# A change to a kernel

A Trainium2 kernel in Tile for eight cores. Each change is traced through the code before it is run; then its result is given, and at the end why.

## The inputs

From the reference program:

~~~python
kernel_name = 'mk_seq_preln_d1_jaxref_r4_f66671'
~~~

The reference program's inputs, by name, type and shape, before any split over the cores:

~~~text
L0_attn_x: bfloat16 [2, 2048, 256]
L0_attn_Wq: bfloat16 [256, 256]
L0_attn_bq: bfloat16 [256]
L0_attn_Wk: bfloat16 [256, 256]
L0_attn_bk: bfloat16 [256]
L0_attn_Wv: bfloat16 [256, 256]
L0_attn_bv: bfloat16 [256]
L0_attn_Wo: bfloat16 [256, 256]
L0_attn_bo: bfloat16 [256]
L0_ffn_w_gate: bfloat16 [704, 256]
L0_ffn_w_up: bfloat16 [704, 256]
L0_ffn_w_down: bfloat16 [256, 704]
~~~

## The kernel

This version passes the check below.

~~~python
import math
import numpy as np
import ml_dtypes
import concourse.bass as bass
import concourse.tile as tile
from concourse import mybir
from concourse.libnrt import get_dma_mask_from_physical, logical_to_physical_core_id
BF = mybir.dt.bfloat16
F32 = mybir.dt.float32
I32 = mybir.dt.int32
I16 = mybir.dt.int16
OP = mybir.AluOpType
AF = mybir.ActivationFunctionType
AX = mybir.AxisListType
POOL = mybir.EngineType.Pool
T = 2048
D = 256
NB = 4
GROUP8 = [list(range(8))]
def input_shard_spec():
    return {
        "L0_attn_x": ("core_a", None, None),
        "L0_attn_Wq": (("core_b", "hbm"), None),
        "L0_attn_Wk": (("core_b", "hbm"), None),
        "L0_attn_Wv": (("core_b", "hbm"), None),
        "L0_attn_bq": (("core_b", "hbm"),),
        "L0_attn_bk": (("core_b", "hbm"),),
        "L0_attn_bv": (("core_b", "hbm"),),
        "L0_ffn_w_gate": (("core_a", "core_b", "hbm"), None),
        "L0_ffn_w_up": (("core_a", "core_b", "hbm"), None),
        "L0_ffn_w_down": (("core_a", "core_b", "hbm"), None),
    }
def _consts():
    bf = ml_dtypes.bfloat16
    ident = np.eye(128, dtype=np.float32)
    perm = np.zeros((128, 128), np.float32)
    fold = np.zeros((128, 128), np.float32)
    for h in range(4):
        for r in range(16):
            perm[h * 16 + r, 32 * h + r] = 1.0
            if r < 8:
                perm[h * 16 + r + 8, 32 * h + 16 + r] = -1.0
            else:
                perm[h * 16 + r - 8, 32 * h + 16 + r] = 1.0
            fold[32 * h + r, 32 * h + r] = 1.0
            fold[32 * h + 16 + r, 32 * h + r] = 1.0
    hb = np.zeros((128, 4), np.float32)
    for i in range(64):
        hb[i, i // 16] = 1.0 / 16
    cb = np.concatenate([ident, perm, fold, hb], axis=1).astype(bf)
    pos = np.arange(1, T + 1, dtype=np.float64)
    theta = 2500.0 ** (-2.0 * np.arange(8) / 16)
    rope = np.zeros((128, T), np.float64)
    for h in range(4):
        for r in range(16):
            rope[32 * h + r] = np.cos(pos * theta[r % 8])
            rope[32 * h + 16 + r] = np.sin(pos * theta[r % 8])
    g = -4 * 0.55 * np.sqrt(2 * np.log(pos)) / 3
    cf = np.zeros((128, 20), np.float32)
    cf[:, :16] = g.reshape(16, 128).T
    cf[16::32, 16] = 1.0
    cf[:, 17] = -0.5
    return cb, rope.astype(bf), cf
def kernel(tc, ins, outs):
    nc = tc.nc
    out = outs[0]
    x = ins["L0_attn_x"]
    cb_np, rope_np, cf_np = _consts()
    cb_d = nc.inline_tensor(cb_np, name="cb")
    rope_d = nc.inline_tensor(rope_np, name="rope")
    cf_d = nc.inline_tensor(cf_np, name="cf")
    pid = nc.sync.partition_id()
    tok0 = (pid & 3) * 128
    with (
        tc.sbuf_pool(name="const", bufs=1) as cp,
        tc.sbuf_pool(name="work", bufs=2) as wp,
        tc.sbuf_pool(name="pp", bufs=4) as pp,
        tc.psum_pool(name="psS", bufs=2) as psS,
        tc.psum_pool(name="psO", bufs=1) as psO,
        tc.psum_pool(name="psM", bufs=2) as psM,
    ):
        cb = cp.tile([128, 388], BF, name="cb_s")
        rope = cp.tile([128, T], BF, name="rope_s")
        cf = cp.tile([128, 20], F32, name="cf_s")
        xt = [cp.tile([128, 4, D], BF, name=f"xt{j}") for j in range(NB)]
        xres = cp.tile([128, NB, D], BF, name="xres")
        wnat = cp.tile([64, 3, D], BF, name="wnat")
        brow = cp.tile([1, 128], BF, name="brow")
        bcol = cp.tile([64, 2], BF, name="bcol")
        bo_r = cp.tile([1, D], BF, name="bo_r")
        wo_n = cp.tile([128, 2, 256], BF, name="wo_n")
        wo_p = cp.tile([128, 2, 512], BF, name="wo_p")
        wt = cp.tile([128, 688], BF, name="wt")
        ones = cp.tile([128, 128], BF, name="ones")
        ct = cp.tile([128, 16, 128], BF, name="ct")
        vx = [cp.tile([128, 4, 4, 32], BF, name=f"vx{j}") for j in range(NB)]
        qT = [cp.tile([128, 512], BF, name=f"qT{j}") for j in range(NB)]
        kT = [cp.tile([128, 512], BF, name=f"kT{j}") for j in range(NB)]
        yall = [cp.tile([128, 4, 128], BF, name=f"yall{j}") for j in range(NB)]
        oall = [cp.tile([128, 8, D], BF, name=f"oall{j}") for j in range(NB)]
        wall = cp.tile([128, 8, 608], BF, name="wall")
        piece = cp.tile([128, 608], BF, name="piece")
        ident = cb[:, 0:128]
        perm = cb[0:64, 128:256]
        fold = cb[:, 256:384]
        hb = cb[0:64, 384:388]
        nhalf = cf[:, 17:18]
        def xblk(j):
            return x[0, j * 512 : (j + 1) * 512, :].rearrange("(t p) f -> p t f", p=128)
        nc.sync.dma_start(out=xt[0][:], in_=xblk(0))
        nc.scalar.dma_start(out=cb[:], in_=cb_d[:])
        for i, n in enumerate(("q", "k", "v")):
            nc.scalar.dma_start(out=wnat[:, i, :], in_=ins[f"L0_attn_W{n}"][:, :])
        nc.sync.dma_start(out=rope[:, 0:512], in_=rope_d[:, 0:512])
        nc.sync.dma_start(out=cf[:], in_=cf_d[:])
        for i, n in enumerate(("q", "k")):
            nc.scalar.dma_start(
                out=bcol[:, i : i + 1], in_=ins[f"L0_attn_b{n}"][:].rearrange("(p o) -> p o", o=1)
            )
        nc.sync.dma_start(out=brow[:, 0:64], in_=ins["L0_attn_bv"][:].rearrange("(o p) -> o p", o=1))
        nc.sync.dma_start(out=brow[:, 64:128], in_=ins["L0_attn_bq"][:].rearrange("(o p) -> o p", o=1))
        nc.sync.dma_start(out=xt[1][:], in_=xblk(1))
        nc.vector.memset(wt[64:128, 0:512], 0.0)
        nc.sync.dma_start(out=wt[0:88, 0:256], in_=ins["L0_ffn_w_gate"][:, :])
        nc.sync.dma_start(out=wt[0:88, 256:512], in_=ins["L0_ffn_w_up"][:, :])
        nc.sync.dma_start(
            out=wt[:, 512:688], in_=ins["L0_ffn_w_down"][:, :].rearrange("r (c k) -> (r c) k", c=4)
        )
        nc.sync.dma_start(out=rope[:, 512:T], in_=rope_d[:, 512:T])
        nc.sync.dma_start(out=xt[2][:], in_=xblk(2))
        nc.sync.dma_start(out=xt[3][:], in_=xblk(3))
        nc.sync.dma_start(
            out=wo_n[:], in_=ins["L0_attn_Wo"][:, :].rearrange("(a p) f -> p a f", p=128)
        )
        nc.sync.dma_start(out=bo_r[:], in_=ins["L0_attn_bo"][:].rearrange("(o p) -> o p", o=1))
        for j in range(NB):
            nc.sync.dma_start(out=xres[:, j, :], in_=x[0, bass.ds(tok0 + j * 512, 128), :])
        nc.vector.memset(ones[:], 1.0)
        nc.gpsimd.memset(ct[:], 0.0)
        for j in range(NB):
            nc.gpsimd.memset(vx[j][:], 0.0)
            nc.gpsimd.memset(oall[j][:], 0.0)
        nc.gpsimd.memset(wo_p[:], 0.0)
        with tc.collective(
            replica_groups=GROUP8,
            shared_outs=[wall[:], *[t[:] for t in yall], *[t[:] for t in oall]],
            sems=1 + 2 * NB,
        ) as cc:
            wsem, ysem, osem = cc.sems[0], cc.sems[1 : 1 + NB], cc.sems[1 + NB :]
            wqk = cp.tile([128, 2, 2, 128], BF, name="wqk")
            wvq = cp.tile([128, 2, 128], BF, name="wvq")
            p1 = psM.tile([128, 2, 2, 128], F32, name="m")
            for i in range(2):
                for kt in range(2):
                    nc.tensor.matmul(
                        p1[:, i, kt, :], lhsT=wnat[:, i, kt * 128 : kt * 128 + 128], rhs=perm,
                        start=True, stop=True,
                    )
            nc.scalar.copy(out=wqk[:], in_=p1[:])
            p2 = psM.tile([128, 2, 2, 64], F32, name="m")
            for kt in range(2):
                for w, i in ((0, 2), (1, 0)):
                    nc.tensor.matmul(
                        p2[:, kt, w, :], lhsT=wnat[:, i, kt * 128 : kt * 128 + 128],
                        rhs=ident[0:64, 0:64], start=True, stop=True,
                    )
            nc.scalar.copy(out=wvq[:].rearrange("p k (w o) -> p k w o", w=2), in_=p2[:])
            kl1 = wp.tile([64, 1], F32, name="kl1")
            nc.vector.tensor_reduce(
                out=kl1[:], in_=wnat[:, 1, :], axis=AX.X, op=OP.add, apply_absolute_value=True
            )
            kab = wp.tile([64, 1], F32, name="kab")
            nc.vector.tensor_reduce(
                out=kab[:], in_=bcol[:, 1:2], axis=AX.X, op=OP.max, apply_absolute_value=True
            )
            kv = wp.tile([64, 1], BF, name="kv")
            nc.vector.scalar_tensor_tensor(
                out=kv[:], in0=kl1[:], scalar=1.2533 / 16, in1=kab[:], op0=OP.mult, op1=OP.add
            )
            p3 = psM.tile([128, 8], F32, name="m")
            for i in range(2):
                nc.tensor.matmul(p3[:, i : i + 1], lhsT=perm, rhs=bcol[:, i : i + 1], start=True, stop=True)
            nc.tensor.matmul(
                p3[:, 4:8], lhsT=kv[:, 0:1].to_broadcast([64, 128]), rhs=hb, start=True, stop=True
            )
            bext = cp.tile([128, 8], F32, name="bext")
            nc.vector.tensor_copy(out=bext[:, 0:2], in_=p3[:, 0:2])
            nc.vector.tensor_copy(out=bext[:, 4:8], in_=p3[:, 4:8])
            gk = cp.tile([128, 16, 4], F32, name="gk")
            nc.vector.tensor_tensor(
                out=gk[:],
                in0=cf[:, 0:16].unsqueeze(2).to_broadcast([128, 16, 4]),
                in1=bext[:, 4:8].unsqueeze(1).to_broadcast([128, 16, 4]),
                op=OP.mult,
            )
            def layernorm(src, n, xh, tag):
                st = wp.tile([128, n, 6], F32, name=f"st{tag}")
                mv = wp.tile([128, n, 2], F32, name=f"mv{tag}")
                for t in range(n):
                    nc.vector.bn_stats(out=st[:, t, :], in_=src[:, t, :])
                    nc.vector.bn_aggr(out=mv[:, t, :], in_=st[:, t, :])
                ve = wp.tile([128, n], F32, name=f"ve{tag}")
                nc.gpsimd.tensor_scalar(
                    out=ve[:], in0=mv[:, :, 1], scalar1=1e-5, scalar2=1.0, op0=OP.add, op1=OP.mult
                )
                rs = wp.tile([128, n], F32, name=f"rs{tag}")
                nc.gpsimd.tensor_tensor(
                    out=rs[:], in0=ve[:], in1=nhalf.to_broadcast([128, n]), op=OP.pow
                )
                for t in range(n):
                    nc.vector.tensor_scalar(
                        out=xh[:, t, :], in0=src[:, t, :], scalar1=mv[:, t, 0:1], scalar2=rs[:, t : t + 1],
                        op0=OP.subtract, op1=OP.mult,
                    )
            def project(j):
                xh = wp.tile([128, 4, D], BF, name="xh")
                layernorm(xt[j], 4, xh, "a")
                xT = wp.tile([128, 2, 512], BF, name="xT")
                pt = psM.tile([128, 2, 512], BF, name="m")
                for t in range(4):
                    for kt in range(2):
                        nc.tensor.transpose(
                            pt[:, kt, t * 128 : t * 128 + 128], xh[:, t, kt * 128 : kt * 128 + 128], ident
                        )
                if j == 0:
                    nc.scalar.copy(out=xT[:], in_=pt[:])
                else:
                    nc.vector.tensor_copy(out=xT[:], in_=pt[:])
                pv = psM.tile([128, 4, 128], F32, name="m")
                for t in range(4):
                    for kt in range(2):
                        nc.tensor.matmul(
                            pv[:, t, :], lhsT=xT[:, kt, t * 128 : t * 128 + 128], rhs=wvq[:, kt, :],
                            start=(kt == 0), stop=False,
                        )
                    nc.tensor.matmul(pv[:, t, :], lhsT=ones[0:1, :], rhs=brow[:], start=False, stop=True)
                nc.vector.tensor_copy(
                    out=vx[j][:, :, :, 0:16], in_=pv[:, :, 0:64].rearrange("p t (h d) -> p t h d", h=4)
                )
                qm = wp.tile([128, 4, 4], F32, name="qm")
                nc.vector.tensor_reduce(
                    out=qm[:], in_=pv[:, :, 64:128].rearrange("p t (h d) -> p t h d", h=4),
                    axis=AX.X, op=OP.max, apply_absolute_value=True,
                )
                nc.vector.tensor_tensor(
                    out=ct[:, 4 * j : 4 * j + 4, 16::32], in0=qm[:], in1=gk[:, 4 * j : 4 * j + 4, :], op=OP.mult
                )
                for i, dst in ((1, kT[j]), (0, qT[j])):
                    pq = psM.tile([128, 512], F32, name="m")
                    for kt in range(2):
                        nc.tensor.matmul(
                            pq[:], lhsT=wqk[:, i, kt, :], rhs=xT[:, kt, :], start=(kt == 0), stop=(kt == 1)
                        )
                    tr = wp.tile([128, 512], BF, name=f"tr{i}")
                    nc.vector.scalar_tensor_tensor(
                        out=tr[:], in0=pq[:], scalar=bext[:, i : i + 1], in1=rope[:, j * 512 : j * 512 + 512],
                        op0=OP.add, op1=OP.mult,
                    )
                    pf = psM.tile([128, 512], F32, name="m")
                    nc.tensor.matmul(pf[:], lhsT=fold, rhs=tr[:], start=True, stop=(i == 1))
                    if i == 0:
                        for t in range(4):
                            nc.tensor.matmul(
                                pf[:, t * 128 : t * 128 + 128], lhsT=ct[:, 4 * j + t, :], rhs=ident,
                                start=False, stop=(t == 3),
                            )
                        if j == 0:
                            nc.scalar.copy(out=dst[:], in_=pf[:])
                        else:
                            nc.vector.tensor_copy(out=dst[:], in_=pf[:])
                    else:
                        nc.vector.tensor_scalar(
                            out=dst[:], in0=pf[:], scalar1=cf[:, 16:17], scalar2=1.0, op0=OP.add, op1=OP.mult
                        )
            def attention(j):
                o = psO.tile([128, 512], F32, name="o")
                l = psO.tile([128, 512], F32, name="l")
                steps = [(kt, p) for kt in range(4 * j + 4) for p in range(2)]
                last = 4 * j + 3
                pend = []
                def scores(kt, p):
                    q0 = max(0, (kt - 4 * j) * 128)
                    s = psS.tile([128, 2, 512], F32, name="s")
                    for hh in range(2):
                        r = 32 * (2 * p + hh)
                        nc.tensor.matmul(
                            s[:, hh, q0:512],
                            lhsT=kT[kt // 4][r : r + 32, (kt % 4) * 128 : (kt % 4) * 128 + 128],
                            rhs=qT[j][r : r + 32, q0:512], start=True, stop=True, tile_position=(r, 0),
                        )
                    pr = pp.tile([128, 2, 512], BF, name="p")
                    nc.scalar.activation(out=pr[:, :, q0:512], in_=s[:, :, q0:512], func=AF.Exp, scale=0.25)
                    if kt >= 4 * j:
                        nc.gpsimd.affine_select(
                            out=pr[:, :, q0 : q0 + 128], in_=pr[:, :, q0 : q0 + 128],
                            pattern=[[0, 2], [1, 128]], compare_op=OP.is_ge, fill=0.0, base=0,
                            channel_multiplier=-1,
                        )
                    return kt, p, q0, pr
                def av(kt, p, q0, pr):
                    for dst, what in ((o, 0), (l, 1)):
                        for hh in range(2):
                            h = 2 * p + hh
                            r = 32 * h
                            lhsT = vx[kt // 4][:, kt % 4, h, :] if what == 0 else ones[:, 0:32]
                            nc.tensor.matmul(
                                dst[r : r + 32, q0:512], lhsT=lhsT, rhs=pr[:, hh, q0:512],
                                start=(kt == 0), stop=(kt == last), tile_position=(0, r),
                                skip_group_check=True,
                            )
                for st in steps:
                    pend.append(scores(*st))
                    if len(pend) > 2:
                        av(*pend.pop(0))
                for e in pend:
                    av(*e)
                rl = wp.tile([128, 512], F32, name="rl")
                nc.vector.reciprocal(out=rl[:], in_=l[:])
                yT = wp.tile([128, 512], BF, name="yT")
                nc.vector.tensor_tensor(out=yT[:], in0=o[:], in1=rl[:], op=OP.mult)
                return yT
            def targets(arm, ranks):
                res = []
                for r in ranks:
                    phys = logical_to_physical_core_id(arm.logical - arm.logical % 8 + r, arm.node_id_4)
                    res.append((phys % 8, get_dma_mask_from_physical(int(arm) % 128, phys)))
                return res
            def send_y(j, yT):
                for arm in tc.SwitchCoreId([POOL], n=128):
                    me = arm.logical % 8
                    b, g = me // 4, me % 4
                    tr = []
                    for s, (pnc, _) in enumerate(targets(arm, [4 * b + s for s in range(4)])):
                        tr.append(
                            bass.RemoteDMATransfer(
                                dma_engine_mask=0xF << (4 * ((s - g) % 4)),
                                src=yT[:, s * 128 : s * 128 + 128],
                                dst=bass.Dst(
                                    yall[j][:, g, :], rid=arm.pa.rid, pnc=pnc, write_sem=ysem[j].sem
                                ),
                            )
                        )
                    cc.remote_dma_fused(tr)
                cc.wait_inc(ysem[j], 16, acquire=[yall[j][:]])
            def send_o(j, ot):
                for arm in tc.SwitchCoreId([POOL], n=128):
                    me = arm.logical % 8
                    ((pnc, mask),) = targets(arm, [0])
                    cc.remote_dma(
                        oall[j][:, me, :], ot[:], remote_sem=osem[j], pid=pnc, routing_id=arm.pa.rid,
                        dma_engine_mask=mask,
                    )
                    if me == 0:
                        total = 0
                        for r in range(8):
                            pr = logical_to_physical_core_id(arm.logical + r, arm.node_id_4)
                            total += bin(get_dma_mask_from_physical(pr, int(arm) % 128)).count("1")
                        cc.wait_inc(osem[j], total, acquire=[oall[j][:]])
                for b in range(2):
                    eng = nc.sync
                    eng.dma_start(
                        out=out[b, j * 512 : j * 512 + 512, :].rearrange("(g p) f -> p g f", g=4),
                        in_=oall[j][:, 4 * b : 4 * b + 4, :],
                    )
            def quant_exact(src, nb, dst):
                v = src.rearrange("p (n e) -> p n e", e=16)
                am = wp.tile([128, nb], F32, name="wam")
                nc.vector.tensor_reduce(out=am[:], in_=v, axis=AX.X, op=OP.max, apply_absolute_value=True)
                sc = wp.tile([128, nb], F32, name="wsc")
                nc.vector.tensor_scalar(
                    out=sc[:], in0=am[:], scalar1=1.0 / 6, scalar2=1e-12, op0=OP.mult, op1=OP.max
                )
                inv = wp.tile([128, nb], F32, name="winv")
                nc.vector.reciprocal(out=inv[:], in_=sc[:])
                nc.vector.tensor_scalar(
                    out=inv[:], in0=inv[:], scalar1=1.0 - 2.0**-22, scalar2=None, op0=OP.mult
                )
                xn = wp.tile([128, nb, 16], F32, name="wxn")
                nc.vector.tensor_tensor(
                    out=xn[:], in0=v, in1=inv[:].unsqueeze(2).to_broadcast([128, nb, 16]), op=OP.mult
                )
                ex = wp.tile([128, nb, 16], F32, name="wex")
                nc.vector.tensor_single_scalar(
                    out=ex[:].bitcast(I32), in_=xn[:].bitcast(I32), scalar=0x7F800000, op=OP.bitwise_and
                )
                nc.vector.tensor_scalar(
                    out=ex[:], in0=ex[:], scalar1=1.0, scalar2=1.5 * 2.0**22, op0=OP.max, op1=OP.mult
                )
                nc.vector.tensor_tensor(out=xn[:], in0=xn[:], in1=ex[:], op=OP.add)
                nc.vector.tensor_tensor(out=xn[:], in0=xn[:], in1=ex[:], op=OP.subtract)
                nc.vector.tensor_tensor(
                    out=dst.rearrange("p (n e) -> p n e", e=16), in0=xn[:],
                    in1=sc[:].unsqueeze(2).to_broadcast([128, nb, 16]), op=OP.mult,
                )
            def quant(src, nb, dst, tag):
                v = src.rearrange("p (n e) -> p n e", e=16)
                am = wp.tile([128, nb], F32, name=f"am{tag}")
                nc.vector.tensor_reduce(out=am[:], in_=v, axis=AX.X, op=OP.max, apply_absolute_value=True)
                sc = wp.tile([128, nb], F32, name=f"sc{tag}")
                nc.vector.tensor_scalar(
                    out=sc[:], in0=am[:], scalar1=1.0 / 6, scalar2=1e-12, op0=OP.mult, op1=OP.max
                )
                inv = wp.tile([128, nb], F32, name=f"inv{tag}")
                nc.vector.reciprocal(out=inv[:], in_=sc[:])
                xn = wp.tile([128, nb, 16], BF, name=f"xn{tag}")
                nc.vector.tensor_tensor(
                    out=xn[:], in0=v, in1=inv[:].unsqueeze(2).to_broadcast([128, nb, 16]), op=OP.mult
                )
                ex = wp.tile([128, nb, 16], BF, name=f"ex{tag}")
                nc.vector.tensor_single_scalar(
                    out=ex[:].bitcast(I16), in_=xn[:].bitcast(I16), scalar=0x7F80, op=OP.bitwise_and
                )
                nc.vector.tensor_scalar(
                    out=ex[:], in0=ex[:], scalar1=1.0, scalar2=96.0, op0=OP.max, op1=OP.mult
                )
                nc.vector.tensor_tensor(out=xn[:], in0=xn[:], in1=ex[:], op=OP.add)
                nc.vector.tensor_tensor(out=xn[:], in0=xn[:], in1=ex[:], op=OP.subtract)
                nc.vector.tensor_tensor(
                    out=dst.rearrange("p (n e) -> p n e", e=16), in0=xn[:],
                    in1=sc[:].unsqueeze(2).to_broadcast([128, nb, 16]), op=OP.mult,
                )
            def ffn_weights():
                wq = cp.tile([128, 688], BF, name="wq")
                quant_exact(wt[:], 43, wq[:])
                pt = psM.tile([128, 4, 128], BF, name="m")
                for i in range(4):
                    nc.tensor.transpose(pt[:, i, 0:88], wq[0:88, i * 128 : i * 128 + 128], ident[0:88, 0:88])
                nc.vector.tensor_copy(
                    out=piece[:, 0:352].rearrange("p (i o) -> p i o", i=4), in_=pt[:, :, 0:88]
                )
                pd = psM.tile([128, 2, 128], BF, name="m")
                for hf in range(2):
                    nc.tensor.transpose(pd[0:88, hf, :], wq[:, 512 + hf * 88 : 600 + hf * 88], ident)
                nc.gpsimd.memset(piece[64:128, 352:608], 0.0)
                for hf in range(2):
                    nc.vector.tensor_copy(
                        out=piece[0:88, 352 + hf * 128 : 480 + hf * 128].rearrange("p (c r) -> p c r", c=4),
                        in_=pd[0:88, hf, :].rearrange("p (r c) -> p c r", c=4),
                    )
                inc = cc.remote_dma_broadcast_einops(
                    wall[:], piece[:], remote_sem=wsem, repeat="R p f -> S p R f"
                )
                cc.wait_inc(wsem, inc, acquire=[wall[:]])
            woT = cp.tile([128, 4, D], BF, name="woT")
            def wo_prep():
                nc.gpsimd.tensor_copy(
                    out=wo_p[:].rearrange("p a (s d) -> p a s d", d=32)[:, :, :, 0:16],
                    in_=wo_n[:].rearrange("p a (s d) -> p a s d", d=16),
                )
                for s in range(4):
                    po = psM.tile([128, 2, 128], F32, name="m")
                    for a in range(2):
                        nc.tensor.matmul(
                            po[:, a, :], lhsT=wo_p[:, a, s * 128 : s * 128 + 128], rhs=ident, start=True, stop=True
                        )
                    nc.vector.tensor_copy(out=woT[:, s, :].rearrange("p (a o) -> p a o", a=2), in_=po[:])
            def ffn(j):
                po = psM.tile([128, D], F32, name="m")
                for s in range(4):
                    nc.tensor.matmul(po[:], lhsT=yall[j][:, s, :], rhs=woT[:, s, :], start=(s == 0), stop=False)
                nc.tensor.matmul(po[:], lhsT=ones[0:1, :], rhs=bo_r[:], start=False, stop=True)
                x1 = wp.tile([128, 1, D], F32, name="x1")
                nc.vector.tensor_tensor(out=x1[:, 0, :], in0=po[:], in1=xres[:, j, :], op=OP.add)
                x2 = wp.tile([128, 1, D], BF, name="x2")
                layernorm(x1, 1, x2, "b")
                x2q = wp.tile([128, D], BF, name="x2q")
                quant(x2[:, 0, :], 16, x2q[:], "x")
                pt = psM.tile([128, 2, 128], BF, name="m")
                for kt in range(2):
                    nc.tensor.transpose(pt[:, kt, :], x2q[:, kt * 128 : kt * 128 + 128], ident)
                x2T = wp.tile([128, 2, 128], BF, name="x2T")
                nc.vector.tensor_copy(out=x2T[:], in_=pt[:])
                h = wp.tile([128, 704], BF, name="h")
                for hf in range(2):
                    gu = []
                    for w in range(2):
                        pg = psM.tile([128, 4, 88], F32, name="m")
                        for kt in range(2):
                            o0 = w * 176 + kt * 88
                            nc.tensor.matmul(
                                pg[:], lhsT=x2T[:, kt, :], rhs=wall[:, 4 * hf : 4 * hf + 4, o0 : o0 + 88],
                                start=(kt == 0), stop=(kt == 1),
                            )
                        gu.append(pg[:].rearrange("p r i -> p (r i)"))
                    th = wp.tile([128, 352], F32, name="th")
                    nc.scalar.activation(out=th[:], in_=gu[0], func=AF.Tanh, scale=0.5)
                    u1 = wp.tile([128, 352], F32, name="u1")
                    nc.vector.scalar_tensor_tensor(
                        out=u1[:], in0=th[:], scalar=1.0, in1=gu[1], op0=OP.add, op1=OP.mult
                    )
                    nc.vector.scalar_tensor_tensor(
                        out=h[:, hf * 352 : hf * 352 + 352], in0=u1[:], scalar=0.5, in1=gu[0],
                        op0=OP.mult, op1=OP.mult,
                    )
                hq = wp.tile([128, 704], BF, name="hq")
                quant(h[:], 44, hq[:], "h")
                ph = psM.tile([128, 8, 128], BF, name="m")
                for r in range(8):
                    nc.tensor.transpose(ph[0:88, r, :], hq[:, r * 88 : r * 88 + 88], ident)
                hT = wp.tile([88, 8, 128], BF, name="hT")
                nc.vector.tensor_copy(out=hT[:], in_=ph[0:88, :, :])
                pd = psM.tile([128, 8, 32], F32, name="m")
                for t in range(8):
                    c, hf = t // 2, t % 2
                    o0 = 352 + hf * 128 + c * 32
                    nc.tensor.matmul(
                        pd[:], lhsT=hT[:, t, :], rhs=wall[0:88, :, o0 : o0 + 32], start=(t == 0), stop=(t == 7)
                    )
                ot = wp.tile([128, D], BF, name="ot")
                nc.vector.tensor_tensor(
                    out=ot[:], in0=x1[:, 0, :], in1=pd[:].rearrange("p r o -> p (r o)"), op=OP.add
                )
                send_o(j, ot)
            project(0)
            project(1)
            ffn_weights()
            wo_prep()
            for j in range(NB):
                yT = attention(j)
                send_y(j, yT)
                if j + 2 < NB:
                    project(j + 2)
                ffn(j)
~~~

## The check

Each version is built for the chip and then run in the instruction-level simulator with its race detector on. The run must end, and the outputs must be finite and agree with the reference within bounds. A version can fail by a data race, a semaphore race, a deadlock, NaN or inf, wrong values, a read of memory that it has not written, or a refusal by the build. The simulator fills memory that was never written with NaN and refuses most reads of bytes that still belong to an earlier tile. Tile gives a tile its slot at its first write; tiles of one tag take their slots in the order in which the code first writes them, while other ready work may be reordered; a deadlock over slots is found when the kernel is built.

## Change 1, to the kernel above

~~~diff
--- before.py
+++ after.py
@@ -16,6 +16,7 @@
 T = 2048
 D = 256
 NB = 4
+LAG = 3
 GROUP8 = [list(range(8))]
 def input_shard_spec():
     return {
@@ -47,7 +48,12 @@
     hb = np.zeros((128, 4), np.float32)
     for i in range(64):
         hb[i, i // 16] = 1.0 / 16
-    cb = np.concatenate([ident, perm, fold, hb], axis=1).astype(bf)
+    e0 = np.zeros((128, 128), np.float32)
+    e0[0] = 1.0
+    kk, qq = np.meshgrid(np.arange(128), np.arange(128), indexing="ij")
+    neg = np.where(kk > qq, -1e6, 0.0)
+    zer = np.zeros((128, 128), np.float32)
+    cb = np.concatenate([ident, perm, fold, e0, neg, zer, hb], axis=1).astype(bf)
     pos = np.arange(1, T + 1, dtype=np.float64)
     theta = 2500.0 ** (-2.0 * np.arange(8) / 16)
     rope = np.zeros((128, T), np.float64)
@@ -74,39 +80,42 @@
     with (
         tc.sbuf_pool(name="const", bufs=1) as cp,
         tc.sbuf_pool(name="work", bufs=2) as wp,
-        tc.sbuf_pool(name="pp", bufs=4) as pp,
+        tc.sbuf_pool(name="pp", bufs=6) as pp,
         tc.psum_pool(name="psS", bufs=2) as psS,
         tc.psum_pool(name="psO", bufs=1) as psO,
-        tc.psum_pool(name="psM", bufs=2) as psM,
+        tc.psum_pool(name="psM", bufs=3) as psM,
     ):
-        cb = cp.tile([128, 388], BF, name="cb_s")
+        cb = cp.tile([128, 772], BF, name="cb_s")
         rope = cp.tile([128, T], BF, name="rope_s")
         cf = cp.tile([128, 20], F32, name="cf_s")
         xt = [cp.tile([128, 4, D], BF, name=f"xt{j}") for j in range(NB)]
         xres = cp.tile([128, NB, D], BF, name="xres")
         wnat = cp.tile([64, 3, D], BF, name="wnat")
-        brow = cp.tile([1, 128], BF, name="brow")
+        brow = cp.tile([128, 128], BF, name="brow")
         bcol = cp.tile([64, 2], BF, name="bcol")
-        bo_r = cp.tile([1, D], BF, name="bo_r")
+        bo_r = cp.tile([128, D], BF, name="bo_r")
+        xrb = cp.tile([128, NB, D], F32, name="xrb")
         wo_n = cp.tile([128, 2, 256], BF, name="wo_n")
-        wo_p = cp.tile([128, 2, 512], BF, name="wo_p")
         wt = cp.tile([128, 688], BF, name="wt")
-        ones = cp.tile([128, 128], BF, name="ones")
         ct = cp.tile([128, 16, 128], BF, name="ct")
-        vx = [cp.tile([128, 4, 4, 32], BF, name=f"vx{j}") for j in range(NB)]
+        vx = [cp.tile([128, 4, 4, 17], BF, name=f"vx{j}") for j in range(NB)]
         qT = [cp.tile([128, 512], BF, name=f"qT{j}") for j in range(NB)]
         kT = [cp.tile([128, 512], BF, name=f"kT{j}") for j in range(NB)]
-        yall = [cp.tile([128, 4, 128], BF, name=f"yall{j}") for j in range(NB)]
+        yall = [cp.tile([128, D], BF, name=f"yall{j}") for j in range(NB)]
         oall = [cp.tile([128, 8, D], BF, name=f"oall{j}") for j in range(NB)]
         wall = cp.tile([128, 8, 608], BF, name="wall")
         piece = cp.tile([128, 608], BF, name="piece")
         ident = cb[:, 0:128]
         perm = cb[0:64, 128:256]
         fold = cb[:, 256:384]
-        hb = cb[0:64, 384:388]
+        e0 = cb[:, 384:512]
+        neg = cb[:, 512:640]
+        zer = cb[:, 640:768]
+        hb = cb[0:64, 768:772]
         nhalf = cf[:, 17:18]
         def xblk(j):
             return x[0, j * 512 : (j + 1) * 512, :].rearrange("(t p) f -> p t f", p=128)
+        nc.vector.memset(brow[:], 0.0)
         nc.sync.dma_start(out=xt[0][:], in_=xblk(0))
         nc.scalar.dma_start(out=cb[:], in_=cb_d[:])
         for i, n in enumerate(("q", "k", "v")):
@@ -117,8 +126,8 @@
             nc.scalar.dma_start(
                 out=bcol[:, i : i + 1], in_=ins[f"L0_attn_b{n}"][:].rearrange("(p o) -> p o", o=1)
             )
-        nc.sync.dma_start(out=brow[:, 0:64], in_=ins["L0_attn_bv"][:].rearrange("(o p) -> o p", o=1))
-        nc.sync.dma_start(out=brow[:, 64:128], in_=ins["L0_attn_bq"][:].rearrange("(o p) -> o p", o=1))
+        nc.sync.dma_start(out=brow[0:1, 0:64], in_=ins["L0_attn_bv"][:].rearrange("(o p) -> o p", o=1))
+        nc.sync.dma_start(out=brow[0:1, 64:128], in_=ins["L0_attn_bq"][:].rearrange("(o p) -> o p", o=1))
         nc.sync.dma_start(out=xt[1][:], in_=xblk(1))
         nc.vector.memset(wt[64:128, 0:512], 0.0)
         nc.sync.dma_start(out=wt[0:88, 0:256], in_=ins["L0_ffn_w_gate"][:, :])
@@ -132,15 +141,18 @@
         nc.sync.dma_start(
             out=wo_n[:], in_=ins["L0_attn_Wo"][:, :].rearrange("(a p) f -> p a f", p=128)
         )
-        nc.sync.dma_start(out=bo_r[:], in_=ins["L0_attn_bo"][:].rearrange("(o p) -> o p", o=1))
+        nc.sync.dma_start(
+            out=bo_r[:], in_=ins["L0_attn_bo"][:].rearrange("(o p) -> o p", o=1).to_broadcast([128, D])
+        )
         for j in range(NB):
             nc.sync.dma_start(out=xres[:, j, :], in_=x[0, bass.ds(tok0 + j * 512, 128), :])
-        nc.vector.memset(ones[:], 1.0)
-        nc.gpsimd.memset(ct[:], 0.0)
+        nc.gpsimd.memset(ct[:, 0:4, :], 0.0)
         for j in range(NB):
-            nc.gpsimd.memset(vx[j][:], 0.0)
-            nc.gpsimd.memset(oall[j][:], 0.0)
-        nc.gpsimd.memset(wo_p[:], 0.0)
+            nc.gpsimd.memset(vx[j][:], 1.0)
+        nc.gpsimd.memset(ct[:, 4:16, :], 0.0)
+        nc.gpsimd.tensor_tensor(
+            out=xrb[:], in0=xres[:], in1=bo_r[:].unsqueeze(1).to_broadcast([128, NB, D]), op=OP.add
+        )
         with tc.collective(
             replica_groups=GROUP8,
             shared_outs=[wall[:], *[t[:] for t in yall], *[t[:] for t in oall]],
@@ -233,7 +245,7 @@
                             pv[:, t, :], lhsT=xT[:, kt, t * 128 : t * 128 + 128], rhs=wvq[:, kt, :],
                             start=(kt == 0), stop=False,
                         )
-                    nc.tensor.matmul(pv[:, t, :], lhsT=ones[0:1, :], rhs=brow[:], start=False, stop=True)
+                    nc.tensor.matmul(pv[:, t, :], lhsT=e0, rhs=brow[:], start=False, stop=True)
                 nc.vector.tensor_copy(
                     out=vx[j][:, :, :, 0:16], in_=pv[:, :, 0:64].rearrange("p t (h d) -> p t h d", h=4)
                 )
@@ -272,60 +284,69 @@
                         nc.vector.tensor_scalar(
                             out=dst[:], in0=pf[:], scalar1=cf[:, 16:17], scalar2=1.0, op0=OP.add, op1=OP.mult
                         )
+            obank = {}
+            ybuf = {}
+            pend = []
+            def scores(j, kt, p):
+                q0 = max(0, (kt - 4 * j) * 128)
+                s = psS.tile([128, 2, 512], F32, name="s")
+                for hh in range(2):
+                    r = 32 * (2 * p + hh)
+                    nc.tensor.matmul(
+                        s[:, hh, q0:512],
+                        lhsT=kT[kt // 4][r : r + 32, (kt % 4) * 128 : (kt % 4) * 128 + 128],
+                        rhs=qT[j][r : r + 32, q0:512], start=True, stop=(kt < 4 * j), tile_position=(r, 0),
+                        skip_group_check=True,
+                    )
+                if kt >= 4 * j:
+                    for hh in range(2):
+                        nc.tensor.matmul(
+                            s[:, hh, q0 : q0 + 128], lhsT=ident, rhs=neg, start=False, stop=True,
+                            skip_group_check=True,
+                        )
+                pr = pp.tile([128, 2, 512], BF, name="p")
+                nc.scalar.activation(out=pr[:, :, q0:512], in_=s[:, :, q0:512], func=AF.Exp, scale=0.25)
+                pend.append((j, kt, p, pr))
+                if len(pend) > LAG:
+                    av()
+            def av():
+                j, kt, p, pr = pend.pop(0)
+                if kt == 0 and p == 0:
+                    obank[j] = psO.tile([128, 4, 4, 17], F32, name="o")
+                    nc.tensor.matmul(
+                        obank[j][:].rearrange("p a h d -> p (a h d)"), lhsT=zer, rhs=cb[:, 0:272],
+                        start=True, stop=False, skip_group_check=True,
+                    )
+                o = obank[j]
+                for hh in range(2):
+                    h = 2 * p + hh
+                    for qt in range(max(0, kt - 4 * j), 4):
+                        nc.tensor.matmul(
+                            o[:, qt, h, :], lhsT=pr[:, hh, qt * 128 : qt * 128 + 128],
+                            rhs=vx[kt // 4][:, kt % 4, h, :], start=False, stop=(kt == 4 * j + qt),
+                            skip_group_check=True,
+                        )
+                if kt == 4 * j + 3 and p == 1:
+                    of = o[:].rearrange("p a h d -> p (a h) d")
+                    rl = wp.tile([128, 16], F32, name="rl")
+                    nc.vector.reciprocal(out=rl[:], in_=of[:, :, 16])
+                    y = wp.tile([128, 4, 64], BF, name="y")
+                    nc.vector.tensor_tensor(
+                        out=y[:].rearrange("p a (h d) -> p (a h) d", d=16), in0=of[:, :, 0:16],
+                        in1=rl[:].unsqueeze(2).to_broadcast([128, 16, 16]), op=OP.mult,
+                    )
+                    send_y(j, y)
             def attention(j):
-                o = psO.tile([128, 512], F32, name="o")
-                l = psO.tile([128, 512], F32, name="l")
-                steps = [(kt, p) for kt in range(4 * j + 4) for p in range(2)]
-                last = 4 * j + 3
-                pend = []
-                def scores(kt, p):
-                    q0 = max(0, (kt - 4 * j) * 128)
-                    s = psS.tile([128, 2, 512], F32, name="s")
-                    for hh in range(2):
-                        r = 32 * (2 * p + hh)
-                        nc.tensor.matmul(
-                            s[:, hh, q0:512],
-                            lhsT=kT[kt // 4][r : r + 32, (kt % 4) * 128 : (kt % 4) * 128 + 128],
-                            rhs=qT[j][r : r + 32, q0:512], start=True, stop=True, tile_position=(r, 0),
-                        )
-                    pr = pp.tile([128, 2, 512], BF, name="p")
-                    nc.scalar.activation(out=pr[:, :, q0:512], in_=s[:, :, q0:512], func=AF.Exp, scale=0.25)
-                    if kt >= 4 * j:
-                        nc.gpsimd.affine_select(
-                            out=pr[:, :, q0 : q0 + 128], in_=pr[:, :, q0 : q0 + 128],
-                            pattern=[[0, 2], [1, 128]], compare_op=OP.is_ge, fill=0.0, base=0,
-                            channel_multiplier=-1,
-                        )
-                    return kt, p, q0, pr
-                def av(kt, p, q0, pr):
-                    for dst, what in ((o, 0), (l, 1)):
-                        for hh in range(2):
-                            h = 2 * p + hh
-                            r = 32 * h
-                            lhsT = vx[kt // 4][:, kt % 4, h, :] if what == 0 else ones[:, 0:32]
-                            nc.tensor.matmul(
-                                dst[r : r + 32, q0:512], lhsT=lhsT, rhs=pr[:, hh, q0:512],
-                                start=(kt == 0), stop=(kt == last), tile_position=(0, r),
-                                skip_group_check=True,
-                            )
-                for st in steps:
-                    pend.append(scores(*st))
-                    if len(pend) > 2:
-                        av(*pend.pop(0))
-                for e in pend:
-                    av(*e)
-                rl = wp.tile([128, 512], F32, name="rl")
-                nc.vector.reciprocal(out=rl[:], in_=l[:])
-                yT = wp.tile([128, 512], BF, name="yT")
-                nc.vector.tensor_tensor(out=yT[:], in0=o[:], in1=rl[:], op=OP.mult)
-                return yT
+                for kt in range(4 * j + 4):
+                    for p in range(2):
+                        scores(j, kt, p)
             def targets(arm, ranks):
                 res = []
                 for r in ranks:
                     phys = logical_to_physical_core_id(arm.logical - arm.logical % 8 + r, arm.node_id_4)
                     res.append((phys % 8, get_dma_mask_from_physical(int(arm) % 128, phys)))
                 return res
-            def send_y(j, yT):
+            def send_y(j, y):
                 for arm in tc.SwitchCoreId([POOL], n=128):
                     me = arm.logical % 8
                     b, g = me // 4, me % 4
@@ -334,16 +355,17 @@
                         tr.append(
                             bass.RemoteDMATransfer(
                                 dma_engine_mask=0xF << (4 * ((s - g) % 4)),
-                                src=yT[:, s * 128 : s * 128 + 128],
+                                src=y[:, s, :],
                                 dst=bass.Dst(
-                                    yall[j][:, g, :], rid=arm.pa.rid, pnc=pnc, write_sem=ysem[j].sem
+                                    yall[j][:, g * 64 : g * 64 + 64], rid=arm.pa.rid, pnc=pnc, write_sem=ysem[j].sem
                                 ),
                             )
                         )
                     cc.remote_dma_fused(tr)
                 cc.wait_inc(ysem[j], 16, acquire=[yall[j][:]])
-            def send_o(j, ot):
-                for arm in tc.SwitchCoreId([POOL], n=128):
+            def send_o(j):
+                ot = olist[j]
+                for arm in tc.SwitchCoreId([POOL, mybir.EngineType.SP], n=128):
                     me = arm.logical % 8
                     ((pnc, mask),) = targets(arm, [0])
                     cc.remote_dma(
@@ -356,12 +378,11 @@
                             pr = logical_to_physical_core_id(arm.logical + r, arm.node_id_4)
                             total += bin(get_dma_mask_from_physical(pr, int(arm) % 128)).count("1")
                         cc.wait_inc(osem[j], total, acquire=[oall[j][:]])
-                for b in range(2):
-                    eng = nc.sync
-                    eng.dma_start(
-                        out=out[b, j * 512 : j * 512 + 512, :].rearrange("(g p) f -> p g f", g=4),
-                        in_=oall[j][:, 4 * b : 4 * b + 4, :],
-                    )
+                        for b in range(2):
+                            nc.sync.dma_start(
+                                out=out[b, j * 512 : j * 512 + 512, :].rearrange("(g p) f -> p g f", g=4),
+                                in_=oall[j][:, 4 * b : 4 * b + 4, :],
+                            )
             def quant_exact(src, nb, dst):
                 v = src.rearrange("p (n e) -> p n e", e=16)
                 am = wp.tile([128, nb], F32, name="wam")
@@ -396,12 +417,13 @@
                 v = src.rearrange("p (n e) -> p n e", e=16)
                 am = wp.tile([128, nb], F32, name=f"am{tag}")
                 nc.vector.tensor_reduce(out=am[:], in_=v, axis=AX.X, op=OP.max, apply_absolute_value=True)
-                sc = wp.tile([128, nb], F32, name=f"sc{tag}")
+                sc = wp.tile([128, nb], BF, name=f"sc{tag}")
                 nc.vector.tensor_scalar(
                     out=sc[:], in0=am[:], scalar1=1.0 / 6, scalar2=1e-12, op0=OP.mult, op1=OP.max
                 )
-                inv = wp.tile([128, nb], F32, name=f"inv{tag}")
-                nc.vector.reciprocal(out=inv[:], in_=sc[:])
+                inv = wp.tile([128, nb], BF, name=f"inv{tag}")
+                with nc.allow_low_precision(reason="the block scale multiplies bf16 data"):
+                    nc.vector.reciprocal(out=inv[:], in_=sc[:])
                 xn = wp.tile([128, nb, 16], BF, name=f"xn{tag}")
                 nc.vector.tensor_tensor(
                     out=xn[:], in0=v, in1=inv[:].unsqueeze(2).to_broadcast([128, nb, 16]), op=OP.mult
@@ -441,26 +463,24 @@
                     wall[:], piece[:], remote_sem=wsem, repeat="R p f -> S p R f"
                 )
                 cc.wait_inc(wsem, inc, acquire=[wall[:]])
-            woT = cp.tile([128, 4, D], BF, name="woT")
+            woT = cp.tile([128, 2, D], BF, name="woT")
             def wo_prep():
-                nc.gpsimd.tensor_copy(
-                    out=wo_p[:].rearrange("p a (s d) -> p a s d", d=32)[:, :, :, 0:16],
-                    in_=wo_n[:].rearrange("p a (s d) -> p a s d", d=16),
-                )
-                for s in range(4):
-                    po = psM.tile([128, 2, 128], F32, name="m")
+                po = psM.tile([128, 2, 2, 128], BF, name="m")
+                for kt in range(2):
                     for a in range(2):
-                        nc.tensor.matmul(
-                            po[:, a, :], lhsT=wo_p[:, a, s * 128 : s * 128 + 128], rhs=ident, start=True, stop=True
-                        )
-                    nc.vector.tensor_copy(out=woT[:, s, :].rearrange("p (a o) -> p a o", a=2), in_=po[:])
+                        nc.tensor.transpose(po[:, kt, a, :], wo_n[:, a, kt * 128 : kt * 128 + 128], ident)
+                nc.vector.tensor_copy(out=woT[:].rearrange("p k (a o) -> p k a o", a=2), in_=po[:])
             def ffn(j):
+                py = psM.tile([128, 2, 128], BF, name="m")
+                for kt in range(2):
+                    nc.tensor.transpose(py[:, kt, :], yall[j][:, kt * 128 : kt * 128 + 128], ident)
+                yT = wp.tile([128, 2, 128], BF, name="yT")
+                nc.vector.tensor_copy(out=yT[:], in_=py[:])
                 po = psM.tile([128, D], F32, name="m")
-                for s in range(4):
-                    nc.tensor.matmul(po[:], lhsT=yall[j][:, s, :], rhs=woT[:, s, :], start=(s == 0), stop=False)
-                nc.tensor.matmul(po[:], lhsT=ones[0:1, :], rhs=bo_r[:], start=False, stop=True)
+                for kt in range(2):
+                    nc.tensor.matmul(po[:], lhsT=yT[:, kt, :], rhs=woT[:, kt, :], start=(kt == 0), stop=(kt == 1))
                 x1 = wp.tile([128, 1, D], F32, name="x1")
-                nc.vector.tensor_tensor(out=x1[:, 0, :], in0=po[:], in1=xres[:, j, :], op=OP.add)
+                nc.vector.tensor_tensor(out=x1[:, 0, :], in0=po[:], in1=xrb[:, j, :], op=OP.add)
                 x2 = wp.tile([128, 1, D], BF, name="x2")
                 layernorm(x1, 1, x2, "b")
                 x2q = wp.tile([128, D], BF, name="x2q")
@@ -506,18 +526,29 @@
                     nc.tensor.matmul(
                         pd[:], lhsT=hT[:, t, :], rhs=wall[0:88, :, o0 : o0 + 32], start=(t == 0), stop=(t == 7)
                     )
-                ot = wp.tile([128, D], BF, name="ot")
+                ot = wp.tile([128, D], BF, name=f"ot{j}")
                 nc.vector.tensor_tensor(
                     out=ot[:], in0=x1[:, 0, :], in1=pd[:].rearrange("p r o -> p (r o)"), op=OP.add
                 )
-                send_o(j, ot)
+                olist[j] = ot
+            olist = {}
             project(0)
+            attention(0)
             project(1)
             ffn_weights()
             wo_prep()
-            for j in range(NB):
-                yT = attention(j)
-                send_y(j, yT)
-                if j + 2 < NB:
-                    project(j + 2)
-                ffn(j)
+            attention(1)
+            project(2)
+            ffn(0)
+            attention(2)
+            project(3)
+            ffn(1)
+            send_o(0)
+            attention(3)
+            ffn(2)
+            while pend:
+                av()
+            send_o(1)
+            send_o(2)
+            ffn(3)
+            send_o(3)
~~~

### Trace

1. Hunks in order.
- `LAG = 3`. `cb` grows to 772 columns with `e0`, `neg`, `zer`.
- `pp` goes 4 to 6 slots, `psM` 2 to 3; `psO` loses tag `l`.
- `brow` and `bo_r` get 128 rows. `xrb` is new; `ones` and `wo_p` go. `vx` becomes 17 wide, `yall` [128, 256].
- The memsets of `oall` go; `vx` is set to 1.0; `ct` is cleared in two parts.
- The `pv` bias matmul uses `e0`.
- Attention has a shared `pend`, a mask added by matmul, and `o` [128,4,4,17]; `send_y` is called inside `av`.
- `send_o` moves the output DMAs into `if me == 0`, with SP in the switch.
- `quant` holds `sc` and `inv` in BF.
- `wo_prep` and `ffn` transpose; `ot{j}` tags; new driver order.

2. Constants. The concatenation is 6×128+4 = 772 columns. Offsets are ident 0, perm 128, fold 256, e0 384, neg 512, zer 640, hb 768, and the slices match. The float64 `neg` only raises the dtype before `.astype(bf)`.

3. PSUM. `s` is [128,2,512] F32, 4 KiB or two banks, times 2 = 4 banks. `o` is 272×4 = 1088 B, one bank. `psM` takes 3; its largest tiles (`p1`, `pv`, `pq`, `pf`, `pt` [128,2,512] BF, `ph`) are 2 KiB. The sum is 8 of 8, so it fits exactly.

4. `brow`: does any row stay unwritten? `nc.vector.memset(brow[:], 0.0)` precedes the two DMAs into `brow[0:1, ...]`, and Tile orders the overlapping writes. `e0[0] = 1.0` gives out[m,n] = brow[0,n], the former bias.

5. `xrb`. `bo_r` is filled by a DRAM source with a repeated partition dimension; the Trainium skill allows a DMA source to repeat. GpSimd reads and writes only SBUF here. `xres` is filled by four DMAs before it. `ffn` then adds PSUM `po` and SBUF `xrb`, one PSUM input.

6. Scores, j=0, kt=0, p=0: q0=0. hh=0 writes bank 0 from rows 0..31, hh=1 writes bank 1 from rows 32..63, both start=True, stop=False. Then `lhsT=ident, rhs=neg` adds to columns 0:128 of each bank with start=False. The bits are set by the score matmul, so it adds. ident.T @ neg puts −1e6 at [k,q] where k>q, the complement of the removed `affine_select`. exp(−2.5e5) is 0. For kt=3, q0=384, columns 384:512 only. For j=3, kt=5: stop=True and no mask. So the values agree.

7. Can the mask matmul collide with the score matmul in one bank? The skill's PSUM page warns of different row tiles writing one bank at once. The second write here is a full 128-row matmul, which uses the very rows r..r+31 of the first; the two cannot be disjoint row tiles running side by side. The TensorE page also says matmuls start and complete in program order. The two narrow tiles (hh=0, hh=1) target separate banks. This suspicion closes there.

8. `av`, accumulation. At kt=0, p=0 the `zer` matmul writes all 272 columns with start=True: zeros, since `cb` is finite, and every bit set. All later matmuls use start=False, so none clears another's bits in the shared bank. For kt=2 of j=0, qt runs 2..3 and reads `pr` columns 256:512, while `pr` was written from q0=256. For kt=0 of j=3, qt is 0..3 with q0=0. No unwritten `pr` column is read.

9. `vx` column 16 stays 1.0 because the copy writes `0:16`; thus `of[:, :, 16]` is the sum. Offsets are 34 B multiples, element-aligned for bf16. Row sums include the diagonal, so they are positive, as before.

10. `pend`, slots. It reaches 4 and pops one: after attention(0), 8 steps, 3 remain (kt=2 p=1, kt=3 p=0, p=1). In attention(1) the first three scores pop those and run `send_y(0)`; the fourth pop allocates `obank[1]`. The single `o` slot is released after the `y` product, which is issued earlier. At most four `pr` are live against 6 slots, so no slot cycle.

11. Does each `ffn` follow its `send_y`? ffn(0) comes after attention(1), ffn(1) after attention(2), ffn(2) after attention(3), and ffn(3) after `while pend: av()`. `olist` is set before send_o(0), (1), (2), (3), and `olist = {}` precedes the calls.

12. `send_y`. `y[:, s, :]` is [128,64], tokens s·128.. and four local heads; the destination is columns g·64. Four senders on 4 engines each give 16, matching the wait. All four column blocks fill 256. `acquire=[yall[j][:]]` precedes the transposes in `ffn`.

13. Wo. `po[:, kt, a, :]` is the transpose of Wo[a·128+p, kt·128+i], so `woT[i, kt, out]`; `py` gives features by tokens with the same order g·64+h·16+d. A bf16 transpose writes a bf16 tile, in even contiguous runs.

14. `oall` without memset: who writes it before the read? Only core 0 now reads it, after `cc.wait_inc(osem[j], total, acquire=...)`, and eight senders fill slots 0..7. Other cores run no output DMA, so the zeros they once sent are no longer needed there. What the harness does with other cores' `out` is not shown; real data previously reached core 0 alone.

15. The DMAs sit on SP while the wait is on Pool; SP is in the switch list and the acquire names the same bytes, which is the tracked dependency. Core 0's wait in send_o(0) needs only others' ffn(0), itself fed by send_y(0), issued earlier on every core. No cross-core cycle appears.

16. `quant`: bf16 `sc` moves the scale by at most about 0.4%, and `inv` likewise. The maximum maps near 6.0, which still rounds to 6 at step 2. A few values near a rounding edge flip, on top of the flips from the already bf16 `xn`. The reduce `am` stays F32, and the reciprocal is inside `allow_low_precision`.

17. Weighing. No certain fault was found. Residual risks are the mask matmul's sharing of a bank with row-tiled scores, and the output DMA inside the switch. The riskiest new access is the read of un-memset `oall`, closed by `cc.wait_inc(osem[j], total, acquire=[oall[j][:]])` under `if me == 0`. The forecast is that the version passes.

Verdict before the run: it passes the check (chance of passing: 77 in 100).

### Result

The version passed the check.

## Why change 1 passed

A near version read memory that it had not written, or went out of bounds:

~~~text
concourse.bass_interp.WorkerFailure: Worker process crashed during simulation: 2 (exit code 1), 3 (exit code 1), 4 (exit code 1), 5 (exit code 1), 6 (exit code 1), 7 (exit code 1), 8 (exit code 1)
Worker 2 raised RuntimeError: Attempt to read data for sbuf tensor oall0_146 (id: 38) accessed memory that's uninitialized
(The other workers' errors are in this exception's `raised`, and on stderr.)
~~~

From that version to this one:

~~~diff
--- before.py
+++ after.py
@@ -116,4 +116,5 @@
         def xblk(j):
             return x[0, j * 512 : (j + 1) * 512, :].rearrange("(t p) f -> p t f", p=128)
+        nc.vector.memset(brow[:], 0.0)
         nc.sync.dma_start(out=xt[0][:], in_=xblk(0))
         nc.scalar.dma_start(out=cb[:], in_=cb_d[:])
@@ -130,5 +131,4 @@
         nc.sync.dma_start(out=xt[1][:], in_=xblk(1))
         nc.vector.memset(wt[64:128, 0:512], 0.0)
-        nc.vector.memset(brow[:], 0.0)
         nc.sync.dma_start(out=wt[0:88, 0:256], in_=ins["L0_ffn_w_gate"][:, :])
         nc.sync.dma_start(out=wt[0:88, 256:512], in_=ins["L0_ffn_w_up"][:, :])
@@ -366,5 +366,5 @@
             def send_o(j):
                 ot = olist[j]
-                for arm in tc.SwitchCoreId([POOL], n=128):
+                for arm in tc.SwitchCoreId([POOL, mybir.EngineType.SP], n=128):
                     me = arm.logical % 8
                     ((pnc, mask),) = targets(arm, [0])
@@ -379,10 +379,9 @@
                             total += bin(get_dma_mask_from_physical(pr, int(arm) % 128)).count("1")
                         cc.wait_inc(osem[j], total, acquire=[oall[j][:]])
-                for b in range(2):
-                    eng = nc.sync
-                    eng.dma_start(
-                        out=out[b, j * 512 : j * 512 + 512, :].rearrange("(g p) f -> p g f", g=4),
-                        in_=oall[j][:, 4 * b : 4 * b + 4, :],
-                    )
+                        for b in range(2):
+                            nc.sync.dma_start(
+                                out=out[b, j * 512 : j * 512 + 512, :].rearrange("(g p) f -> p g f", g=4),
+                                in_=oall[j][:, 4 * b : 4 * b + 4, :],
+                            )
             def quant_exact(src, nb, dst):
                 v = src.rearrange("p (n e) -> p n e", e=16)
~~~

The easiest place to break was the output store of `oall`. Change 1 removes `nc.gpsimd.memset(oall[j][:], 0.0)`, and the sends go only to rank 0 (`targets(arm, [0])`), so on the other seven cores nothing writes `oall`.

In the near version the `nc.sync.dma_start` loop stood after the `for arm` loop, so every core read its own `oall`. The run stopped with seven crashed workers, 2 to 8. Worker 2's message names `oall0_146` as uninitialized; the other workers' messages are not printed, but likely say the same of their copies. Worker 1 is not listed and is likely core 0. The diff mends a second fault, which the message does not concern: in the near version `nc.vector.memset(brow[:], 0.0)` stood after the two DMAs into `brow[0:1, ...]` and would have cleared the biases that they load.

In the passing version the loop sits under `if me == 0`, with SP added to `SwitchCoreId` so that SP branches as well. Core 0's read is safe because `cc.wait_inc(osem[j], total, acquire=[oall[j][:]])` stands before it in the same arm. That call executes nothing; it makes later accesses to the acquired buffer wait for the count, and the eight senders fill `oall[j][:, me, :]` for `me` 0 to 7.

The rule is the check's, confirmed by the message: SBUF memory never written may as a rule not be read by a DMA. The kernel before change 1 had the same unguarded store, and the removed memset protected it there.

The trace in hindsight. The forecast was right, and step 14 decided it: only core 0 reads `oall`, and all eight slots are filled first.

Step 15 is false twice. "the wait is on Pool": by default `cc.wait_inc` executes nothing on any engine; the SP store itself is held through `acquire`. "needs only others' ffn(0)": `total` sums over `range(8)`, so core 0's own send is counted too.

Step 14 left open what the harness does with other cores' `out`, whose handling is not printed; the pass shows that the check does not need their stores. Step 16's "A few values near a rounding edge flip" was an estimate; the pass puts the result within bounds. Step 7's bank sharing passed in the simulator, which settles nothing for the chip.

To carry over. When a change drops the memset of a buffer that remote sends fill on one core only, check that every read of it is confined to that core's arm, follows the acquiring `cc.wait_inc`, and that the reading engine is in the switch list.
